# Software pipelining by tile of the attention output projection at the start of mix, on the vector, scalar and tensor engines

A Trainium2 kernel in raw Bass, reviewed for correctness before it was run.

## The reference

~~~python
import numpy as np
import jax
import jax.numpy as jnp
def _softmax(x, axis=-1):
    return jax.nn.softmax(x, axis=axis)
def _gelu(x):
    return jax.nn.gelu(x, approximate=True)
def _silu(x):
    return jax.nn.silu(x)
def _sigmoid(x):
    return jax.nn.sigmoid(x)
def _layernorm(x, axis=-1, eps=1e-05):
    m = jnp.mean(x, axis=axis, keepdims=True)
    v = jnp.var(x, axis=axis, keepdims=True)
    return (x - m) / jnp.sqrt(v + eps)
def _scatter_add(tgt, idx, src, axis=0):
    return tgt.at[idx].add(src)
def _segment_sum(src, seg, n):
    return jax.ops.segment_sum(src, seg, n)
kernel_name = 'mk_adj_ffn_d1_adj_r2_be3e5a'
def setup_inputs(seed: int=0):
    np.random.seed(seed)
    _w = jnp.asarray
    def _rec_inputs():
        import jax
        import jax.numpy as jnp
        _gk = jax.random.key(seed)
        x = -0.0005207 + 1.001 * jax.random.normal(jax.random.fold_in(_gk, 1), (3327, 256), jnp.float32)
        _a = jax.random.bernoulli(jax.random.fold_in(_gk, 2), 0.00120228, (3327, 3327))
        _a = jnp.logical_or(_a, jnp.swapaxes(_a, -1, -2))
        _a = jnp.logical_or(_a, jnp.eye(3327, dtype=bool))
        _af = _a.astype(jnp.float32)
        adj = _af
        return (x, adj)
    x, adj = _rec_inputs()
    def _L0_gnn_setup():
        import jax, jax.numpy as jnp
        import numpy as np
        N = 2048
        INPUT_DIM = 256
        KEY_DIM = 64
        OUT_DIM = 256
        N_HEADS = 8
        def _xavier_normal(key, shape, gain):
            fan_in, fan_out = (shape[-2], shape[-1])
            std = gain * (2.0 / (fan_in + fan_out)) ** 0.5
            return jax.random.normal(key, shape, dtype=jnp.float32) * std
        key = jax.random.key(seed)
        kx, ka, kk, kq, kv, ko = jax.random.split(key, 6)
        gain = 2.0 ** 0.5
        node_matrix = jax.random.normal(kx, (N, INPUT_DIM), dtype=jnp.float32)
        adjacency_matrix = jax.random.randint(ka, (N, N), 0, 2).astype(jnp.float32)
        Wks = _xavier_normal(kk, (N_HEADS, INPUT_DIM, KEY_DIM), gain)
        Wqs = _xavier_normal(kq, (N_HEADS, INPUT_DIM, KEY_DIM), gain)
        Wvs = _xavier_normal(kv, (N_HEADS, INPUT_DIM, KEY_DIM), gain)
        Wo = _xavier_normal(ko, (N_HEADS, KEY_DIM, OUT_DIM), gain)
        return {'node_matrix': node_matrix, 'adjacency_matrix': adjacency_matrix, 'Wks': Wks, 'Wqs': Wqs, 'Wvs': Wvs, 'Wo': Wo}
    _L0_gnn_all = _L0_gnn_setup()
    _L0_gnn_in = {k: v for k, v in _L0_gnn_all.items() if k in ('Wks', 'Wqs', 'Wvs', 'Wo')}
    del _L0_gnn_all
    def _L0_ffn_setup():
        import jax, jax.numpy as jnp
        import numpy as np
        E = 8
        TOP_K = 2
        D = 256
        H = 512
        B, S = (16, 2048)
        key = jax.random.key(seed)
        ks = jax.random.split(key, 10)
        sd = lambda fan_in: 1.0 / np.sqrt(fan_in)
        x = jax.random.normal(ks[0], (B, S, D), dtype=jnp.float32)
        gw1 = jax.random.uniform(ks[1], (D, D // 2), jnp.float32, -sd(D), sd(D))
        gb1 = jnp.zeros((D // 2,), jnp.float32)
        gw2 = jax.random.uniform(ks[2], (D // 2, E), jnp.float32, -sd(D // 2), sd(D // 2))
        gb2 = jnp.zeros((E,), jnp.float32)
        we1 = jax.random.uniform(ks[3], (E, D, H), jnp.float32, -sd(D), sd(D))
        be1 = jnp.zeros((E, H), jnp.float32)
        we2 = jax.random.uniform(ks[4], (E, H, D), jnp.float32, -sd(H), sd(H))
        be2 = jnp.zeros((E, D), jnp.float32)
        return {'x': x, 'gw1': gw1, 'gb1': gb1, 'gw2': gw2, 'gb2': gb2, 'we1': we1, 'be1': be1, 'we2': we2, 'be2': be2}
    _L0_ffn_all = _L0_ffn_setup()
    _L0_ffn_in = {k: v for k, v in _L0_ffn_all.items() if k in ('gw1', 'gb1', 'gw2', 'gb2', 'we1', 'be1', 'we2', 'be2')}
    del _L0_ffn_all
    return {'x': x, 'adj': adj, 'L0_gnn_Wks': _L0_gnn_in['Wks'], 'L0_gnn_Wqs': _L0_gnn_in['Wqs'], 'L0_gnn_Wvs': _L0_gnn_in['Wvs'], 'L0_gnn_Wo': _L0_gnn_in['Wo'], 'L0_ffn_gw1': _L0_ffn_in['gw1'], 'L0_ffn_gb1': _L0_ffn_in['gb1'], 'L0_ffn_gw2': _L0_ffn_in['gw2'], 'L0_ffn_gb2': _L0_ffn_in['gb2'], 'L0_ffn_we1': _L0_ffn_in['we1'], 'L0_ffn_be1': _L0_ffn_in['be1'], 'L0_ffn_we2': _L0_ffn_in['we2'], 'L0_ffn_be2': _L0_ffn_in['be2']}
def reference(x, adj, L0_gnn_Wks, L0_gnn_Wqs, L0_gnn_Wvs, L0_gnn_Wo, L0_ffn_gw1, L0_ffn_gb1, L0_ffn_gw2, L0_ffn_gb2, L0_ffn_we1, L0_ffn_be1, L0_ffn_we2, L0_ffn_be2):
    import jax
    import jax.numpy as jnp
    def _L0_gnn_ref(node_matrix, adjacency_matrix, Wks, Wqs, Wvs, Wo):
        import jax, jax.numpy as jnp
        import numpy as np
        N = 2048
        INPUT_DIM = 256
        KEY_DIM = 64
        OUT_DIM = 256
        N_HEADS = 8
        def _xavier_normal(key, shape, gain):
            fan_in, fan_out = (shape[-2], shape[-1])
            std = gain * (2.0 / (fan_in + fan_out)) ** 0.5
            return jax.random.normal(key, shape, dtype=jnp.float32) * std
        n = adjacency_matrix.shape[0]
        adj = jnp.maximum(adjacency_matrix, jnp.eye(n, dtype=adjacency_matrix.dtype))
        keys = jnp.einsum('nj,hjk->hnk', node_matrix, Wks)
        queries = jnp.einsum('nj,hjk->hnk', node_matrix, Wqs)
        values = jnp.einsum('nj,hjk->hnk', node_matrix, Wvs)
        key_dim = Wks.shape[-1]
        atts = jnp.einsum('hqk,hmk->hqm', queries, keys) / key_dim ** 0.5
        atts = atts - 1e+16 * (1.0 - adj)[None, :, :]
        atts = jax.nn.softmax(atts, axis=-1)
        return jnp.einsum('hqm,hmk,hko->qo', atts, values, Wo)
    def _L0_ffn_ref(x, gw1, gb1, gw2, gb2, we1, be1, we2, be2):
        import jax, jax.numpy as jnp
        import numpy as np
        E = 8
        TOP_K = 2
        D = 256
        H = 512
        B, S = (16, 2048)
        b, s, d = x.shape
        xf = x.reshape(-1, d)
        T = xf.shape[0]
        gate_logits = jax.nn.relu(xf @ gw1 + gb1) @ gw2 + gb2
        gate_weights = jax.nn.softmax(gate_logits, axis=-1)
        top_w, top_idx = jax.lax.top_k(gate_weights, TOP_K)
        top_w = jax.nn.softmax(top_w, axis=-1)
        combine = jnp.zeros((T, E), dtype=xf.dtype)
        combine = combine.at[jnp.arange(T)[:, None], top_idx].add(top_w)
        out = jnp.zeros_like(xf)
        for e in range(E):
            h = jax.nn.gelu(xf @ we1[e] + be1[e], approximate=False)
            y = h @ we2[e] + be2[e]
            out = out + combine[:, e:e + 1] * y
        return out.reshape(b, s, d)
    x = x + _L0_gnn_ref(_layernorm(x, axis=-1), adj, L0_gnn_Wks, L0_gnn_Wqs, L0_gnn_Wvs, L0_gnn_Wo)
    x = x + _L0_ffn_ref(_layernorm(x, axis=-1)[None], L0_ffn_gw1, L0_ffn_gb1, L0_ffn_gw2, L0_ffn_gb2, L0_ffn_we1, L0_ffn_be1, L0_ffn_we2, L0_ffn_be2)[0]
    return x
_drawn_inputs = setup_inputs
def setup_inputs(seed=0):
    import zlib
    import numpy as np
    out = dict(_drawn_inputs(seed))
    spreads = {'L0_ffn_gb1': (0.0, 0.423),
     'L0_ffn_gb2': (0.0, 0.277),
     'L0_ffn_be1': (0.0, 0.8),
     'L0_ffn_be2': (0.0, 0.422)}
    factors = {}
    for name, (base, spread) in spreads.items():
        noise = np.random.default_rng([zlib.crc32(name.encode()), seed]).standard_normal(out[name].shape)
        drawn = base * np.exp(spread * noise) if base else spread * noise
        out[name] = jnp.asarray(drawn.astype(out[name].dtype))
    for name, factor in factors.items():
        out[name] = (out[name] * factor).astype(out[name].dtype)
    return out
~~~

## The kernel before

This version passed the check below.

Parts that the change does not touch are left out, as marked.

~~~python
from contextlib import ExitStack
import concourse.bass as bass
from concourse import mybir
F32 = mybir.dt.float32
F16 = mybir.dt.float16
BF16 = mybir.dt.bfloat16
I32 = mybir.dt.int32
ALU = mybir.AluOpType
ACT = mybir.ActivationFunctionType
AX = mybir.AxisListType.X
P = 128
NODES = 3327
TILES = -(-NODES // P)
CHUNKS = TILES // 2
N = TILES * P
C = 2 * P
D = 256
KT = D // P
H, DK = 8, 64
PAIRS = H // 2
EPS = 1e-5
MASKED = 1e16
VW = 2 * DK + 1
E, HID = 8, 512
MT = HID // P
TOP = 2
BLOCKS = TOP * TILES + E
DEPTH = 4
assert BLOCKS % DEPTH == 0
TABLE = {"upper": P, "rows": P, "blocks": BLOCKS, "multiples": TILES, "uses": TOP * TILES, "row": 1, "spare": 1}
TABLES = sum(TABLE.values())
AT = H * DK // P
HI, LO = 0, 1
LOADS = ((0, 5), (5, 10), (10, CHUNKS))
GROUPS = [4, 3, 3, 3, 3, 3, 3, 4]
FIRST = [sum(GROUPS[:g]) for g in range(len(GROUPS))]
NG = len(GROUPS)
assert sum(GROUPS) == TILES and NG % 2 == 0
MAXCOLS = 512
MAXBLOCKS = -(-N // MAXCOLS)
PIECE = 2 * N // H
WITH_GROUP = {6: (2, range(0, 1)), 7: (2, range(1, 3)), 8: (2, range(3, 5)), 1: (1, range(5, 7)),
              2: (1, range(7, 9)), 3: (1, range(9, 11)), 4: (1, range(11, 13)), 5: (1, range(13, 14))}
assert 2 * MAXBLOCKS == 14
POOL_GROUPS = (3,)
DVE_GROUPS = tuple(g for g in range(NG) if g not in POOL_GROUPS)
RING = 2 * MAXBLOCKS + 2
assert RING % 2 == 0
def by_twos(eng, body):
    with eng.Fori(0, CHUNKS // 2) as two:
        for i in range(2):
            body(two * 2 + i, i)
def normalise(sems, src, stats, xT, ident, half, tps, small, loaded, rows_stored=None):
    moments, std, rstd, work = small
    xn, xh, xl = half
    s = sems
    def vector(v):
        for (first, end), sem in loaded:
            v.wait_ge(sem, 16)
            with v.Fori(first, end) as c:
                for u in range(2):
                    v.bn_stats(stats[:, c * 2 + u, :], src[:, c * 2 + u, :]).then_inc(s["stats"], 1)
        v.wait_ge(s["stats"], TILES)
        m0, q0, m1, q1 = (stats[:, :, i] for i in (1, 2, 4, 5))
        v.tensor_tensor(work[:, 1, :], m0, m1, ALU.add).then_inc(s["chain"], 1)
        v.tensor_tensor(work[:, 2, :], m0, m1, ALU.subtract).then_inc(s["chain"], 1)
        v.tensor_tensor(work[:, 3, :], q0, q1, ALU.add).then_inc(s["chain"], 1)
        v.wait_ge(s["chain"], 3)
# ... lines 69 to 87 left out
        def centre(c, i):
            v.wait_ge(s["xl"], c + 1)
            for u in range(2):
                v.tensor_scalar(xn[:, i, u, :], src[:, c * 2 + u, :], moments[:, bass.ds(c * 2 + u, 1)],
                                rstd[:, bass.ds(c * 2 + u, 1)], ALU.subtract, ALU.mult).then_inc(s["xn"], 1)
        def low(c, i):
            v.wait_ge(s["xh"], c + 1)
            v.tensor_tensor(xl[:, i], xn[:, i], xh[:, i], ALU.subtract).then_inc(s["xl"], 1)
        def body(c, i):
            centre(c + 1, 1 - i)
            low(c, i)
# ... lines 99 to 101 left out
    def scalar(a):
# ... lines 103 to 105 left out
        def high(c, i):
            a.wait_ge(s["xn"], c * 2 + 2)
            if rows_stored:
                a.wait_ge(rows_stored[i], (c - i) * 8 + 16)
            a.activation(xh[:, i], xn[:, i], ACT.Copy).then_inc(s["xh"], 1)
        def copy_out(c, i):
            a.wait_ge(s["tp"], c + 1)
            a.activation(xT32[:, :, bass.ds(c * P, P)], tps[i][:, :, :].bitcast(F32), ACT.Copy).then_inc(s["xT"], 1)
        def body(c, i):
            high(c + 1, 1 - i)
            copy_out(c, i)
# ... lines 117 to 119 left out
    def tensor(pe):
        def body(c, i):
            pe.wait_ge(s["xl"], c + 3)
            for u in range(2):
# ... lines 124 to 131 left out
def project(nc, x, adj, w_qk, w_v, eye, q_dram, K, K2, V, spare):
    with ExitStack() as ctx:
        def sb(name, shape, dt):
            return ctx.enter_context(nc.sbuf_tensor(name, shape, dt))
        def ps(name, shape, dt):
            return ctx.enter_context(nc.psum_tensor(name, shape, dt))
        def sem(name):
            return ctx.enter_context(nc.semaphore(name))
# ... lines 140 to 171 left out
        def _(sp):
# ... lines 173 to 181 left out
            def store_chunk(c):
                for half in range(2):
                    pairs, heads = slice(half * 2, half * 2 + 2), slice(half * 4, half * 4 + 4)
                    sp.wait_ge(qk_free, c * PAIRS + half * 2 + 4)
                    for part in (HI, LO):
                        sp.dma_start(q_dram[part, pairs, :, c, :].rearrange("a d n -> d a n"),
                                     qk[0:DK, part, pairs, :]).then_inc(stored[half][part], 16)
                        sp.dma_start(K[part * DK:(part + 1) * DK, heads, bass.ds(c * C, C)],
                                     qk[DK:P, part, pairs, :].rearrange("d p (a n) -> d (p a) n", a=2)).then_inc(stored[half][2 + part], 16)
            with sp.Fori(0, H) as c:
                store_chunk(c)
                sp.wait_ge(norm["xn"], TILES)
                sp.dma_start(spare[:, bass.ds(c * PIECE, PIECE)], adj[c]).then_inc(adj_in, 16)
            with sp.Fori(H, CHUNKS) as c:
# ... lines 196 to 201 left out
        def _(g):
# ... lines 203 to 208 left out
            g.wait_ge(w_hi, 2)
            g.tensor_tensor(wqk[:, LO], wqk32, wqk[:, HI], ALU.subtract).then_inc(w_lo, 1)
            g.tensor_tensor(wv[:, LO], wv32, wv[:, HI], ALU.subtract).then_inc(w_lo, 1)
        @block.vector
        def _(v):
# ... lines 214 to 218 left out
            with v.Fori(0, CHUNKS) as c:
                for pair in range(PAIRS):
                    v.wait_ge(qk_hi, c * PAIRS + pair + 1)
                    v.tensor_tensor(qk[:, LO, pair, :], qk_ps[:, pair % 2, :], qk[:, HI, pair, :],
                                    ALU.subtract).then_inc(qk_free, 1)
                for u in range(2):
                    v.wait_ge(v_hi, c * 2 + u + 1)
                    v.tensor_tensor(V[:, c * 2 + u, :, DK + 1:VW],
                                    v_ps[:, u, :].rearrange("p (h d) -> p h d", h=H),
                                    V[:, c * 2 + u, :, 0:DK], ALU.subtract).then_inc(v_free, 1)
        @block.scalar
        def _(a):
            a.wait_ge(w_loaded, 48)
            a.activation(ident[:, :], eye32[:, :], ACT.Copy).then_inc(w_hi, 1)
            a.wait_ge(split_in, 1)
            a.activation(wqk[:, HI], wqk32, ACT.Copy)
            a.activation(wv[:, HI], wv32, ACT.Copy).then_inc(w_hi, 1)
            scalar(a)
            with a.Fori(0, CHUNKS) as c:
                for pair in range(PAIRS):
                    a.wait_ge(qk_done, c * PAIRS + pair + 1)
                    for done in stored[pair // 2]:
                        a.wait_ge(done, 16 * (c + 1))
                    a.activation(qk[:, HI, pair, :], qk_ps[:, pair % 2, :], ACT.Copy).then_inc(qk_hi, 1)
                for u in range(2):
                    a.wait_ge(v_done, c * 2 + u + 1)
                    a.activation(V[:, c * 2 + u, :, 0:DK],
                                 v_ps[:, u, :].rearrange("p (h d) -> p h d", h=H), ACT.Copy).then_inc(v_hi, 1)
        @block.tensor
        def _(pe):
            pe.wait_ge(w_hi, 1)
            tensor(pe)
            pe.wait_ge(w_lo, 2)
            pe.wait_ge(norm["xT"], CHUNKS)
            with pe.Fori(0, CHUNKS) as c:
                for pair in range(PAIRS):
# ... lines 255 to 269 left out
def attend(nc, adj, adj_t, eye, q_dram, K, K2, V, spare, att_dram):
    with ExitStack() as ctx:
        def sb(name, shape, dt):
            return ctx.enter_context(nc.sbuf_tensor(name, shape, dt))
        def ps(name, shape, dt):
            return ctx.enter_context(nc.psum_tensor(name, shape, dt))
        def sem(name):
            return ctx.enter_context(nc.semaphore(name))
        masks = [sb("mask0", [P, 2, 2 * N], BF16)[:, :, :],
                 spare[:, :].bitcast(BF16).rearrange("p (a n) -> p a n", a=2)]
        Q = sb("Q", [P, 2, H, C], F16)
# ... lines 281 to 322 left out
        def _(sp):
# ... lines 324 to 331 left out
            def load_q2(u, pair, c):
                sp.dma_start(Q2[0:DK, u, :], q_dram[LO, pair, :, c, u * C:(u + 1) * C]).then_inc(q2_in[u], 16)
            def load_k2(u, pair):
                sp.dma_start(K2[0:DK, u, :], K[0:DK, pair * 2 + u, :]).then_inc(k2_in[u], 16)
# ... lines 336 to 344 left out
            def pair_of_steps(step, c, pair, parity, nxt, last):
# ... lines 346 to 364 left out
                sp.wait_ge(att_done, step + 4)
                sp.dma_start(att_dram[c, :, :, bass.ds(pair * 2 * DK, 2 * DK)], att[:, :, :]).then_inc(stored, 16)
            sp.sem_inc(stored, 16)
            over_pairs(sp, pair_of_steps)
# ... lines 369 to 371 left out
        def _(g):
            g.memset(neg[:, :, :], 0.0).then_inc(const_p, 1)
            g.memset(lift[:, :], -MASKED).then_inc(const_p, 1)
            def low_half(s, group):
                cols, i = GROUPS[group] * C, group % 2
                g.wait_ge(probs_done, s * NG + group + 3)
                g.tensor_tensor(prob_hl[:, i, LO, 0:cols], prob[:, i, 0:cols], prob_hl[:, i, HI, 0:cols],
                                ALU.subtract).then_inc(pool_lo_done, 1)
            def pair_of_steps(step, c, pair, parity, nxt, last):
                for u in range(2):
# ... lines 382 to 396 left out
        def _(v):
# ... lines 398 to 414 left out
            def low_half(s, g):
# ... lines 416 to 418 left out
                v.tensor_tensor(prob_hl[:, g % 2, LO, 0:cols], prob[:, g % 2, 0:cols], prob_hl[:, g % 2, HI, 0:cols],
                                ALU.subtract).then_inc(lo_done, 1)
            def invert(s, u):
                v.wait_ge(out_copied, s + 3)
# ... lines 423 to 469 left out
        def _(a):
            a.wait_ge(eye_in, 16)
            a.activation(ident[:, :], prob[:, 0, 0:P], ACT.Copy)
            a.activation(identb[:, :], prob[:, 0, 0:P], ACT.Copy).then_inc(const_a, 1)
            a.wait_ge(const_p, 2)
            def mask_piece(n, k, parity, turned):
# ... lines 476 to 478 left out
            def row_copy(n, u):
                for tile in range(2):
                    a.wait_ge(ring_full, n * RING + 2 * MAXBLOCKS + tile + 1)
                    a.activation(Q2[DK:P, u, tile * P:(tile + 1) * P], ring[DK:P, tile, 0:P],
                                 ACT.Copy).then_inc(row_done, 1)
            def exponents(s, g):
                n = s * NG + g
# ... lines 486 to 491 left out
            def copy_out(s, u):
                a.wait_ge(used, s * NG + NG + 2)
                a.wait_ge(att_done, s + 1)
                a.activation(out_sb[:, u, :, :], outp[:, u, :, 0:VW], ACT.Copy).then_inc(out_copied, 1)
            for turned in range(2):
                for i in range(H // 2):
# ... lines 498 to 610 left out
def mix(nc, x, att_dram, xn_dram, y_dram, table_values, w_o, gw1, gb1, gw2, gb2, we1, be1, we2, be2, eye, before, out):
    with ExitStack() as ctx:
        def sb(name, shape, dt):
            return ctx.enter_context(nc.sbuf_tensor(name, shape, dt))
        def ps(name, shape, dt):
            return ctx.enter_context(nc.psum_tensor(name, shape, dt))
        def sem(name):
            return ctx.enter_context(nc.semaphore(name))
# ... lines 619 to 688 left out
        zeros = sb("zeros", [P, D], F16)
        takenT = attT[:, 0, :].rearrange("p (i k n) -> p i k n", i=2, n=P)
        biased = attT[:, 1, :].bitcast(F32).rearrange("p (i d) -> p i d", i=2)
        hid, hid_hl = att, att_hl
        wo = smallw[:, :, 0:AT * D].rearrange("p a (k n) -> p a k n", k=AT)
        g1 = smallw[:, :, AT * D:AT * D + KT * P].rearrange("p a (k n) -> p a k n", k=KT)
        g2 = smallw[:, :, AT * D + KT * P:]
        att_tp = ps("att_tp", [P, 2, 2 * AT * P], F16)
        proj = ps("proj", [P, 2, 512], F32)
        tps = [ps(f"tpm{u}", [P, 2 * KT, 2 * P], F16) for u in range(2)]
        logit_ps = ps("logit_ps", [P, TILES, E], F32)
        count_ps = ps("count_ps", [P, 2, TILES, E], F32)
        relu_ps = proj
        map_ps = proj[:, 0, 0:4 * BLOCKS]
        taken_ps = [t[:, :, 0:P] for t in tps]
        hid_ps = att_tp[:, :, :].bitcast(F32)
        y_ps = proj
        norm = {k: sem("norm1_" + k) for k in ("stats", "moments", "chain", "std", "xn", "xh", "xl", "tp", "xT")}
        x_in, small_in, const_in = sem("x_in"), sem("small_in"), sem("const_in")
        stage_in, att_in = [sem("stage_in0"), sem("stage_in1")], [sem("att_in0"), sem("att_in1")]
        small_hi, small_lo, consts = sem("small_hi"), sem("small_lo"), sem("constsm")
        w_split, w_hi = sem("w_split"), sem("w_hi1")
        att_hi, att_lo, att_turned, att_t, proj_done, x1_done = (sem("att_hi"), sem("att_lo"), sem("att_turned"),
                                                                 sem("att_t"), sem("proj_done"), sem("x1_done"))
        relu_in, relu_hi, relu_lo, logit_done = sem("relu_in"), sem("relu_hi"), sem("relu_lo"), sem("logit_done")
        chain, exp_done, one_in = sem("gate_chain"), sem("exp_done"), sem("one_in")
        rows_stored = [sem("rows_stored0"), sem("rows_stored1")]
        spare_set, zeroed, y_in, all_stored = sem("spare_set"), sem("zeroed"), [sem("y_in0"), sem("y_in1")], sem("all_stored")
        tables_in, tables_half = sem("tables_in"), sem("tables_half")
        pick_done, counted, experts_done, sorted_done, mapped, node_done = (
            sem("pick_done"), sem("counted"), sem("experts_done"), sem("sorted_done"), sem("mapped"), sem("node_done"))
        taken_in = [sem(f"taken_in{u}") for u in range(DEPTH)]
        index_set, y_stored = sem("index_set"), [sem(f"y_stored{u}") for u in range(DEPTH)]
        turned, turned_copied, biased_done, summed = sem("turned"), sem("turned_copied"), sem("biased_done"), sem("summed")
        both, stored = sem("both"), sem("out_stored")
        hid_done, gelu_done, hid_hi, hid_lo, y_done, y_ready = (
            sem("hid_done"), sem("gelu_done"), sem("hid_hi"), sem("hid_lo"), sem("y_done"), sem("y_ready"))
        block = ctx.enter_context(nc.Block())
        vector, scalar, tensor = normalise(norm, x1, stats, xT, ident[:, :], (xn, xh, xl), tps,
                                           (moments, std, rstd, work), [], rows_stored)
        def table(name):
            names = list(TABLE)
            first = sum(TABLE[n] for n in names[:names.index(name)])
            return tables[:, first:first + TABLE[name]]
        def load_experts(engine, n, count):
            return [engine.value_load(experts_i[0:1, bass.ds(n + k, 1)], min_val=0, max_val=E - 1) for k in range(count)]
        def over_blocks(engine, blocks):
            blocks(0)
            with engine.Fori(1, BLOCKS // DEPTH - 1) as some:
                blocks(some * DEPTH)
            blocks(BLOCKS - DEPTH)
        @block.sync
        def _(sp):
            sp.dma_start(small32[:, 0:AT * D].rearrange("p (k n) -> p k n", k=AT), w_o).then_inc(small_in, 16)
            sp.dma_start(small32[:, AT * D:AT * D + KT * P].rearrange("p (k n) -> p k n", k=KT), gw1).then_inc(small_in, 16)
            sp.dma_start(small32[:, AT * D + KT * P:], gw2).then_inc(small_in, 16)
            sp.dma_start(eye32[:, :], eye).then_inc(small_in, 16)
            for u in range(2):
                sp.dma_start(att[:, u, :], att_dram[0, :, u, :]).then_inc(att_in[u], 16)
            sp.dma_start(x1[:, :, :], x.rearrange("(t p) d -> p t d", p=P)).then_inc(x_in, 16)
            sp.dma_start(tables[:, :], table_values).then_inc(tables_in, 16)
            sp.dma_start(gb1_sb[:, :], gb1).then_inc(const_in, 16)
            sp.dma_start(gb2_sb[:, :], gb2.to_broadcast([P, E])).then_inc(const_in, 16)
            sp.dma_start(be1_sb[:, :, :], be1).then_inc(const_in, 16)
            sp.dma_start(be2_sb[:, :, :].rearrange("p e d -> p (e d)"), be2.to_broadcast([P, E * D])).then_inc(const_in, 16)
            sp.dma_start(before_sb[:, :, :].rearrange("p e d -> p (e d)"), before.to_broadcast([P, E * E])).then_inc(const_in, 16)
            with sp.Fori(1, CHUNKS) as c:
                for u in range(2):
                    sp.wait_ge(att_lo, c * 2 + u - 1)
                    sp.dma_start(att[:, u, :], att_dram[c, :, u, :]).then_inc(att_in[u], 16)
            sp.wait_ge(zeroed, 1)
            sp.dma_start(xn_dram[N:N + P].rearrange("p (a n) -> p a n", a=2),
                         zeros[:, :].unsqueeze(1).to_broadcast([P, 2, D])).then_inc(spare_set, 16)
            for i in range(2):
                sp.sem_inc(rows_stored[i], 16)
            def store_rows(c, i):
                sp.wait_ge(norm["xl"], c + 3)
                sp.dma_start(xn_dram[bass.ds(c * C, C)].rearrange("(u p) n -> p u n", p=P),
                             rows[:, i].rearrange("p u a d -> p u (a d)")).then_inc(rows_stored[i], 16)
# ... lines 768 to 777 left out
            def store_sum(c, i):
                sp.wait_ge(summed, c + 3)
                sp.dma_start(out[bass.ds(c * C, C)].rearrange("(u p) d -> p u d", p=P),
                             x1[:, bass.ds(c * 2, 2), :]).then_inc(stored, 16)
            def last_pass(c, i):
                load_y(c + 1, 1 - i)
# ... lines 784 to 789 left out
        def _(g):
# ... lines 791 to 800 left out
            def split(e, u, nth):
# ... lines 802 to 804 left out
                g.wait_ge(w_hi, e + 1)
                g.tensor_tensor(w1[:, LO, e], stage1[:, u], w1[:, HI, e], ALU.subtract)
                g.tensor_tensor(w2[:, LO, e], stage2[:, u], w2[:, HI, e], ALU.subtract).then_inc(w_split, 1)
            with g.Fori(0, E // 2 - 1) as two:
                for u in range(2):
                    split(two * 2 + u, u, two)
# ... lines 811 to 822 left out
            def take_rows(u):
                g.indirect_dma_start(taken[u], None, xn_dram[:, :],
                                     bass.IndirectOffsetOnAxis(ap=source[u][:, :], axis=0)).then_inc(taken_in[u], 16)
            for n in range(DEPTH):
                take(n, n)
                g.wait_ge(index_set, n + 1)
                take_rows(n)
            def put_block(n, u, indices):
# ... lines 831 to 835 left out
                    g.nop(nofuse=True)
                    take_rows(u)
                if not isinstance(n, int) or n >= DEPTH:
                    g.wait_ge(y_stored[u], (n - u) * (16 // DEPTH))
                g.tensor_copy(target[u][:, :], target_i[:, bass.ds(n, 1)]).then_inc(index_set, 1)
                g.wait_ge(index_set, indices + (2 if more else 1))
                g.wait_ge(y_ready, n + 1)
                g.nop(nofuse=True)
                g.indirect_dma_start(y_dram[:, :], bass.IndirectOffsetOnAxis(ap=target[u][:, :], axis=0), y[u],
                                     None).then_inc(y_stored[u], 16)
            for u in range(DEPTH):
                put_block(u, u, DEPTH + 2 * u)
            with g.Fori(1, BLOCKS // DEPTH - 1) as four:
                for u in range(DEPTH):
                    put_block(four * DEPTH + u, u, (four * DEPTH + u) * 2 + DEPTH)
            for u in range(DEPTH):
                put_block(BLOCKS - DEPTH + u, u, DEPTH + 2 * (BLOCKS - DEPTH) + u)
            for u in range(DEPTH):
                g.wait_ge(y_stored[u], 16 * BLOCKS // DEPTH)
            g.sem_inc(all_stored, 1)
        @block.vector
        def _(v):
            v.wait_ge(small_hi, 1)
            v.tensor_tensor(smallw[:, LO, :], small32[:, :], smallw[:, HI, :], ALU.subtract).then_inc(small_lo, 1)
            with v.Fori(0, CHUNKS) as c:
                for u in range(2):
                    v.wait_ge(att_hi, c * 2 + u + 1)
                    v.tensor_tensor(att_hl[:, u, LO, :], att[:, u, :], att_hl[:, u, HI, :], ALU.subtract).then_inc(att_lo, 1)
                for u in range(2):
                    t = c * 2 + u
                    if u == 0:
                        v.wait_ge(x_in, 16)
                    v.wait_ge(proj_done, t + 1)
                    v.tensor_tensor(x1[:, t, :], proj[:, u, 0:D], x1[:, t, :], ALU.add).then_inc(x1_done, 1)
                    v.wait_ge(x1_done, t + 1)
                    v.bn_stats(stats[:, t, :], x1[:, t, :]).then_inc(norm["stats"], 1)
            vector(v)
            v.wait_ge(const_in, 80)
            with v.Fori(0, CHUNKS) as c:
                for u in range(2):
                    v.wait_ge(relu_hi, c * 2 + u + 1)
                    v.tensor_tensor(relu_hl[:, u, LO, :], relu[:, u, :], relu_hl[:, u, HI, :], ALU.subtract).then_inc(relu_lo, 1)
            steps = [0]
            def link(ins):
                steps[0] += 1
                ins.then_inc(chain, 1)
                v.wait_ge(chain, steps[0])
            def over_experts(row):
                return row.unsqueeze(2).to_broadcast([P, TILES, E])
            v.wait_ge(logit_done, TILES)
            link(v.tensor_tensor(logits[:, :, :], logit_ps[:, :, :], gb2_sb[:, :].unsqueeze(1).to_broadcast([P, TILES, E]), ALU.add))
            link(v.tensor_reduce(gmax[:, 0, :], logits[:, :, :], AX, ALU.max))
            link(v.tensor_tensor(logits[:, :, :], logits[:, :, :], over_experts(gmax[:, 0, :]), ALU.subtract))
            v.wait_ge(exp_done, 1)
            link(v.tensor_reduce(gmax[:, 1, :], gate[:, :, :], AX, ALU.add))
            link(v.reciprocal(gmax[:, 2, :], gmax[:, 1, :]))
            link(v.tensor_tensor(gate[:, :, :], gate[:, :, :], over_experts(gmax[:, 2, :]), ALU.mult))
            v.wait_ge(rows_stored[0], 16 * (2 + CHUNKS // 2))
            v.wait_ge(rows_stored[1], 16 * (1 + CHUNKS // 2))
            this = gate[:, :, :].unsqueeze(3).to_broadcast([P, TILES, E, E])
# ... lines 896 to 902 left out
            link(v.tensor_reduce(gmax[:, 0, :], gate[:, :, :], AX, ALU.max))
            link(v.tensor_tensor(logits[:, :, :], gate[:, :, :], over_experts(gmax[:, 0, :]), ALU.subtract))
            v.wait_ge(exp_done, 2)
            link(v.tensor_tensor(comb[:, :, :], gate[:, :, :], pick[:, :, :], ALU.mult))
# ... lines 907 to 935 left out
            link(v.tensor_scalar(weight_hl[:, HI], weight[:, :], 1.0, None, ALU.mult))
            link(v.tensor_tensor(weight_hl[:, LO], weight[:, :], weight_hl[:, HI], ALU.subtract))
            link(v.tensor_copy(place_i[:, :], place[:, :]))
            link(v.tensor_scalar(row_i[:, :], place_i[:, :], P - 1, None, ALU.bitwise_and))
            link(v.tensor_copy(row[:, :], row_i[:, :]))
            link(v.tensor_tensor(column[:, :], place[:, :], row[:, :], ALU.subtract))
            link(v.tensor_scalar(column[:, :], column[:, :], 1.0 / P, None, ALU.mult))
            USES = TOP * TILES
# ... lines 944 to 949 left out
            link(v.tensor_scalar(facts[:, :, 1], is_block[:, :, :], table("row"), None, ALU.mult))
            for part in (HI, LO):
                link(v.tensor_tensor(facts[:, :, 2 + part], is_block[:, :, :],
                                     weight_hl[:, part].unsqueeze(2).to_broadcast([P, USES, BLOCKS]), ALU.mult))
            v.sem_inc(sorted_done, 1)
            v.wait_ge(mapped, 1)
# ... lines 956 to 969 left out
            def low_half(n, u):
                v.wait_ge(hid_hi, n + 1)
                v.tensor_tensor(hid_hl[:, u, LO, :], hid[:, u, :], hid_hl[:, u, HI, :], ALU.subtract).then_inc(hid_lo, 1)
            def weigh(n, u, e):
                i = u % 2
# ... lines 975 to 980 left out
            def blocks(n):
                experts = load_experts(v, n, DEPTH)
                for u in range(DEPTH):
                    if not isinstance(n, int) or n + u + 1 < BLOCKS:
                        low_half(n + u + 1, (u + 1) % 2)
                    weigh(n + u, u, experts[u])
            v.sem_inc(hid_lo, 2)
            v.sem_inc(biased_done, 2)
            low_half(0, 0)
            over_blocks(v, blocks)
            def add_outputs(c, i):
                v.wait_ge(y_in[i], (c - i) * 16 + 32)
                a = x1[:, bass.ds(c * 2, 2), :]
                v.tensor_tensor(y_back[:, i, 0], y_back[:, i, 0], y_back[:, i, 1], ALU.add).then_inc(both, 1)
                v.wait_ge(both, c + 1)
                v.tensor_tensor(a, a, y_back[:, i, 0], ALU.add).then_inc(summed, 1)
            v.sem_inc(summed, 2)
            by_twos(v, add_outputs)
            add_outputs(CHUNKS - 1, 0)
        @block.scalar
        def _(a):
            a.wait_ge(small_in, 64)
            a.activation(ident[:, :], eye32[:, :], ACT.Copy)
            a.activation(smallw[:, HI, :], small32[:, :], ACT.Copy).then_inc(small_hi, 1)
            with a.Fori(0, CHUNKS) as c:
                for u in range(2):
                    a.wait_ge(att_in[u], 16 * (c + 1))
                    a.activation(att_hl[:, u, HI, :], att[:, u, :], ACT.Copy).then_inc(att_hi, 1)
                for u in range(2):
                    a.wait_ge(att_turned, c * 2 + u + 1)
                    a.activation(attT[:, u, :].bitcast(F32), att_tp[:, u, :].bitcast(F32), ACT.Copy).then_inc(att_t, 1)
            scalar(a)
            a.wait_ge(const_in, 80)
            with a.Fori(0, CHUNKS) as c:
                for u in range(2):
                    a.wait_ge(relu_in, c * 2 + u + 1)
                    a.activation(relu[:, u, :], relu_ps[:, u, 0:P], ACT.Relu, bias=gb1_sb[:, 0:1])
                    a.activation(relu_hl[:, u, HI, :], relu_ps[:, u, 0:P], ACT.Relu, bias=gb1_sb[:, 0:1]).then_inc(relu_hi, 1)
            a.wait_ge(chain, 3)
            a.activation(gate[:, :, :], logits[:, :, :], ACT.Exp).then_inc(exp_done, 1)
            a.wait_ge(chain, 14)
            a.activation(gate[:, :, :], logits[:, :, :], ACT.Exp).then_inc(exp_done, 1)
            a.wait_ge(tables_in, 16)
            a.activation(upper[:, :], table("upper"), ACT.Copy).then_inc(tables_half, 1)
            a.wait_ge(experts_done, 1)
            def copy_turned(n, u):
                a.wait_ge(turned, n + 1)
                a.activation(takenT[:, u].bitcast(F32), taken_ps[u].bitcast(F32), ACT.Copy).then_inc(turned_copied, 1)
            def gelus(n, u, e):
                a.wait_ge(hid_done, n + 1)
                a.wait_ge(hid_lo, n + 1)
                for m in range(MT):
                    ins = a.activation(hid[:, u, m * P:(m + 1) * P], hid_ps[:, u, m * P:(m + 1) * P], ACT.Gelu,
                                       bias=be1_sb[:, e, m:m + 1])
                ins.then_inc(gelu_done, 1)
                a.wait_ge(gelu_done, n + 1)
                a.wait_ge(y_done, n + 1)
                a.activation(hid_hl[:, u, HI, :], hid[:, u, :], ACT.Copy).then_inc(hid_hi, 1)
            experts = load_experts(a, 0, 2)
            for n in range(3):
                copy_turned(n, n % 2)
                if n < 2:
                    gelus(n, n, experts[n])
            def blocks(n):
                there = DEPTH if not isinstance(n, int) else min(DEPTH, BLOCKS - 2 - n)
                experts = load_experts(a, n + 2, there)
                for u in range(there):
                    gelus(n + u + 2, u % 2, experts[u])
                    if not isinstance(n, int) or n + u + 3 < BLOCKS:
                        copy_turned(n + u + 3, (u + 1) % 2)
            over_blocks(a, blocks)
        @block.tensor
        def _(pe):
            TERMS = ((HI, HI), (LO, HI), (HI, LO))
            pe.wait_ge(small_lo, 1)
            with pe.Fori(0, CHUNKS) as c:
                for u in range(2):
                    pe.wait_ge(att_lo, c * 2 + u + 1)
                    for part in (HI, LO):
                        for k in range(AT):
                            i = part * AT + k
                            last = pe.transpose(att_tp[:, u, i * P:(i + 1) * P], att_hl[:, u, part, k * P:(k + 1) * P],
                                                ident[:, :])
                    last.then_inc(att_turned, 1)
                for u in range(2):
                    pe.wait_ge(att_t, c * 2 + u + 1)
                    for n, (ap, wp, k) in enumerate((ap, wp, k) for k in range(AT) for ap, wp in TERMS):
                        i = ap * AT + k
                        last = pe.matmul(proj[:, u, 0:D], attT[:, u, i * P:(i + 1) * P], wo[:, wp, k, :],
                                         start=(n == 0), stop=(n == 3 * AT - 1))
                    last.then_inc(proj_done, 1)
            tensor(pe)
            pe.wait_ge(norm["xT"], CHUNKS)
            with pe.Fori(0, CHUNKS) as c:
                for u in range(2):
                    for n, (wp, xp, k) in enumerate((wp, xp, k) for k in range(KT) for wp, xp in TERMS):
                        last = pe.matmul(relu_ps[:, u, 0:P], g1[:, wp, k, :], xT[:, xp * KT + k, bass.ds(c * C + u * P, P)],
                                         start=(n == 0), stop=(n == 3 * KT - 1))
                    last.then_inc(relu_in, 1)
                for u in range(2):
                    pe.wait_ge(relu_lo, c * 2 + u + 1)
                    for n, (rp, wp) in enumerate(TERMS):
                        last = pe.matmul(logit_ps[:, c * 2 + u, :], relu_hl[:, u, rp, :], g2[:, wp, :],
                                         start=(n == 0), stop=(n == 2))
                    last.then_inc(logit_done, 1)
            pe.wait_ge(pick_done, 1)
            pe.wait_ge(consts, 1)
            pe.wait_ge(tables_half, 1)
            earlier, in_tile = count_ps[:, 0], count_ps[:, 1]
            pe.matmul(earlier, upper[:, :], pick16[:, :, :], start=True, stop=False, skip_group_check=True)
            pe.matmul(in_tile, ones[:, :], pick16[:, :, :], start=False, stop=True, skip_group_check=True)
            for back in range(1, TILES):
                last = pe.matmul(earlier[:, back:, :], ones[:, :], pick16[:, 0:TILES - back, :], start=False,
                                 stop=(back == TILES - 1), skip_group_check=True)
            last.then_inc(counted, 1)
# ... lines 1096 to 1100 left out
            def turn(n, u):
                pe.wait_ge(taken_in[u], (n - u) * (16 // DEPTH) + 16)
                for part in (HI, LO):
                    for k in range(KT):
                        last = pe.transpose(taken_ps[u % 2][:, part * KT + k, :],
                                            taken[u][:, part * D + k * P:part * D + (k + 1) * P], ident[:, :])
                last.then_inc(turned, 1)
            def first(n, i, e):
                pe.wait_ge(turned_copied, n + 1)
                for m in range(MT):
                    for j, (wp, xp, k) in enumerate((wp, xp, k) for k in range(KT) for wp, xp in ((HI, HI), (HI, LO), (LO, HI))):
                        last = pe.matmul(hid_ps[:, i, m * P:(m + 1) * P], w1[:, wp, e, k, m * P:(m + 1) * P],
                                         takenT[:, i, xp * KT + k, :], start=(j == 0), stop=(j == 3 * KT - 1))
                last.then_inc(hid_done, 1)
            def second(n, i, e):
                pe.wait_ge(hid_lo, n + 3)
                pe.wait_ge(biased_done, n + 1)
                for j, (hp, wp, k) in enumerate((hp, wp, k) for k in range(MT) for hp, wp in ((HI, HI), (HI, LO), (LO, HI))):
                    last = pe.matmul(y_ps[:, i, 0:D], hid_hl[:, i, hp, k * P:(k + 1) * P], w2[:, wp, e, k, :],
                                     start=(j == 0), stop=(j == 3 * MT - 1))
                last.then_inc(y_done, 1)
# ... lines 1122 to 1147 left out
def gat_moe(nc, x, adj, adj_t, w_qk, w_v, w_o, gw1, gb1, gw2, gb2, we1, be1, we2, be2, eye, before, table_values, out):
    q_dram = nc.dram_tensor("q_dram", [2, PAIRS, DK, CHUNKS, 2 * C], F16, kind="Internal").ap()
    att_dram = nc.dram_tensor("att_dram", [CHUNKS, P, 2, H * DK], F32, kind="Internal").ap()
    with (nc.sbuf_tensor("K", [P, H, N], F16) as K, nc.sbuf_tensor("K2", [P, 2, N], F16) as K2,
          nc.sbuf_tensor("V", [P, TILES, H, VW], F16) as V, nc.sbuf_tensor("spare", [P, 2 * N], F32) as spare):
        project(nc, x, adj, w_qk, w_v, eye, q_dram, K, K2, V, spare)
        attend(nc, adj, adj_t, eye, q_dram, K, K2, V, spare, att_dram)
    xn_dram = nc.dram_tensor("xn_dram", [N + P, 2 * D], F16, kind="Internal").ap()
    y_dram = nc.dram_tensor("y_dram", [TOP * N + BLOCKS * P, D], F32, kind="Internal").ap()
    mix(nc, x, att_dram, xn_dram, y_dram, table_values, w_o, gw1, gb1, gw2, gb2, we1, be1, we2, be2, eye, before, out)
def kernel(**inputs):
# ... lines 1159 to 1191 left out
    for name, a in arrays.items():
        a = np.ascontiguousarray(a)
        feeds[f"in_{name}"] = a
        args.append(nc.dram_tensor(f"in_{name}", a.shape, mybir.dt.from_np(a.dtype), kind="ExternalInput").ap())
    out = nc.dram_tensor("out", (N, D), F32, kind="ExternalOutput").ap()
# ... lines 1197 to 1201 left out
~~~

## The change

The projection phase of `mix` worked chunk by chunk: two tiles were split and transposed, then the same two were projected, so the engines waited for each other inside every chunk. The change moves to single tiles and staggers the stages. The tensor engine turns tile t+1 before it projects tile t, the scalar engine rounds tile t+1 before it copies the turned tile t, and the vector engine runs its low halves two tiles ahead of the residual add. A helper `over_tiles` drives the steady state on the scalar and tensor engines, with short prologues and epilogues around it and the same double buffers as before.

~~~diff
--- before.py
+++ after.py
@@ -736,8 +736,13 @@
             blocks(0)
             with engine.Fori(1, BLOCKS // DEPTH - 1) as some:
                 blocks(some * DEPTH)
             blocks(BLOCKS - DEPTH)
+        def over_tiles(engine, body):
+            with engine.Fori(0, CHUNKS - 1) as c:
+                for u in range(2):
+                    body(c * 2 + u, u)
+            body(TILES - 2, 0)
         @block.sync
         def _(sp):
             sp.dma_start(small32[:, 0:AT * D].rearrange("p (k n) -> p k n", k=AT), w_o).then_inc(small_in, 16)
             sp.dma_start(small32[:, AT * D:AT * D + KT * P].rearrange("p (k n) -> p k n", k=KT), gw1).then_inc(small_in, 16)
@@ -856,20 +861,25 @@
         @block.vector
         def _(v):
             v.wait_ge(small_hi, 1)
             v.tensor_tensor(smallw[:, LO, :], small32[:, :], smallw[:, HI, :], ALU.subtract).then_inc(small_lo, 1)
-            with v.Fori(0, CHUNKS) as c:
-                for u in range(2):
-                    v.wait_ge(att_hi, c * 2 + u + 1)
-                    v.tensor_tensor(att_hl[:, u, LO, :], att[:, u, :], att_hl[:, u, HI, :], ALU.subtract).then_inc(att_lo, 1)
-                for u in range(2):
-                    t = c * 2 + u
-                    if u == 0:
-                        v.wait_ge(x_in, 16)
-                    v.wait_ge(proj_done, t + 1)
-                    v.tensor_tensor(x1[:, t, :], proj[:, u, 0:D], x1[:, t, :], ALU.add).then_inc(x1_done, 1)
-                    v.wait_ge(x1_done, t + 1)
-                    v.bn_stats(stats[:, t, :], x1[:, t, :]).then_inc(norm["stats"], 1)
+            v.wait_ge(x_in, 16)
+            def att_low(t, u):
+                v.wait_ge(att_hi, t + 1)
+                v.tensor_tensor(att_hl[:, u, LO, :], att[:, u, :], att_hl[:, u, HI, :], ALU.subtract).then_inc(att_lo, 1)
+            def add_projection(t, u):
+                v.wait_ge(proj_done, t + 1)
+                v.tensor_tensor(x1[:, t, :], proj[:, u, 0:D], x1[:, t, :], ALU.add).then_inc(x1_done, 1)
+                v.wait_ge(x1_done, t + 1)
+                v.bn_stats(stats[:, t, :], x1[:, t, :]).then_inc(norm["stats"], 1)
+            for t in range(2):
+                att_low(t, t)
+            with v.Fori(0, CHUNKS - 1) as c:
+                for u in range(2):
+                    att_low(c * 2 + u + 2, u)
+                    add_projection(c * 2 + u, u)
+            for u in range(2):
+                add_projection(TILES - 2 + u, u)
             vector(v)
             v.wait_ge(const_in, 80)
             with v.Fori(0, CHUNKS) as c:
                 for u in range(2):
@@ -1001,15 +1011,20 @@
         def _(a):
             a.wait_ge(small_in, 64)
             a.activation(ident[:, :], eye32[:, :], ACT.Copy)
             a.activation(smallw[:, HI, :], small32[:, :], ACT.Copy).then_inc(small_hi, 1)
-            with a.Fori(0, CHUNKS) as c:
-                for u in range(2):
-                    a.wait_ge(att_in[u], 16 * (c + 1))
-                    a.activation(att_hl[:, u, HI, :], att[:, u, :], ACT.Copy).then_inc(att_hi, 1)
-                for u in range(2):
-                    a.wait_ge(att_turned, c * 2 + u + 1)
-                    a.activation(attT[:, u, :].bitcast(F32), att_tp[:, u, :].bitcast(F32), ACT.Copy).then_inc(att_t, 1)
+            def att_high(t, u):
+                a.wait_ge(att_in[u], (t - u) * 8 + 16)
+                a.activation(att_hl[:, u, HI, :], att[:, u, :], ACT.Copy).then_inc(att_hi, 1)
+            def copy_att_turned(t, u):
+                a.wait_ge(att_turned, t + 1)
+                a.activation(attT[:, u, :].bitcast(F32), att_tp[:, u, :].bitcast(F32), ACT.Copy).then_inc(att_t, 1)
+            def project_tile(t, u):
+                att_high(t + 1, 1 - u)
+                copy_att_turned(t, u)
+            att_high(0, 0)
+            over_tiles(a, project_tile)
+            copy_att_turned(TILES - 1, 1)
             scalar(a)
             a.wait_ge(const_in, 80)
             with a.Fori(0, CHUNKS) as c:
                 for u in range(2):
@@ -1052,24 +1067,29 @@
         @block.tensor
         def _(pe):
             TERMS = ((HI, HI), (LO, HI), (HI, LO))
             pe.wait_ge(small_lo, 1)
-            with pe.Fori(0, CHUNKS) as c:
-                for u in range(2):
-                    pe.wait_ge(att_lo, c * 2 + u + 1)
-                    for part in (HI, LO):
-                        for k in range(AT):
-                            i = part * AT + k
-                            last = pe.transpose(att_tp[:, u, i * P:(i + 1) * P], att_hl[:, u, part, k * P:(k + 1) * P],
-                                                ident[:, :])
-                    last.then_inc(att_turned, 1)
-                for u in range(2):
-                    pe.wait_ge(att_t, c * 2 + u + 1)
-                    for n, (ap, wp, k) in enumerate((ap, wp, k) for k in range(AT) for ap, wp in TERMS):
-                        i = ap * AT + k
-                        last = pe.matmul(proj[:, u, 0:D], attT[:, u, i * P:(i + 1) * P], wo[:, wp, k, :],
-                                         start=(n == 0), stop=(n == 3 * AT - 1))
-                    last.then_inc(proj_done, 1)
+            def turn_att(t, u):
+                pe.wait_ge(att_lo, t + 1)
+                for part in (HI, LO):
+                    for k in range(AT):
+                        i = part * AT + k
+                        last = pe.transpose(att_tp[:, u, i * P:(i + 1) * P], att_hl[:, u, part, k * P:(k + 1) * P],
+                                            ident[:, :])
+                last.then_inc(att_turned, 1)
+            def project_att(t, u):
+                pe.wait_ge(att_t, t + 1)
+                for n, (ap, wp, k) in enumerate((ap, wp, k) for k in range(AT) for ap, wp in TERMS):
+                    i = ap * AT + k
+                    last = pe.matmul(proj[:, u, 0:D], attT[:, u, i * P:(i + 1) * P], wo[:, wp, k, :],
+                                     start=(n == 0), stop=(n == 3 * AT - 1))
+                last.then_inc(proj_done, 1)
+            def project_tile(t, u):
+                turn_att(t + 1, 1 - u)
+                project_att(t, u)
+            turn_att(0, 0)
+            over_tiles(pe, project_tile)
+            project_att(TILES - 1, 1)
             tensor(pe)
             pe.wait_ge(norm["xT"], CHUNKS)
             with pe.Fori(0, CHUNKS) as c:
                 for u in range(2):
~~~

## The check

The check is the build for the chip, then a run in the instruction-level simulator with its race detector on. The run must end, and the outputs must be finite and agree with the reference within bounds. The ways it can end:

A. it passes
B. a data race: two accesses to the same memory (SBUF, PSUM or DRAM) that nothing orders, a PSUM bank conflict among them
C. a semaphore race: a wait that different increments can meet, or an increment or clear that is not ordered with a wait and can change what the wait sees
D. deadlock or hang: instructions wait on each other for ever, whether the build finds the cycle, the simulator stops, or the run times out
E. NaN or inf turns up in an output or on the way
F. wrong values: finite, but they differ from the reference by more than the check allows
G. a read of memory that was never written or still holds another tile's data, or an access out of bounds
H. the build refuses the kernel: no space, an operand or instruction that the hardware rules do not allow, or a check of the builder such as low-precision accumulation
I. the chip stops the program with an error

## The review, before the run

Sizes: TILES = 26 and CHUNKS = 13. `over_tiles` runs t = 0..23 in the loop and t = 24 outside it, and the scalar and tensor engines add tile 25 by hand. Tile t uses slot u = t % 2 of `att`, `att_hl`, `att_tp`, `attT` and `proj`.

**Counts.** `att_hi`, `att_lo`, `att_turned`, `att_t`, `proj_done` and `x1_done` each receive 26 increments from one engine. The wait `att_in[u] >= (t - u) * 8 + 16` gives 16(c+1) for t = 2c+u, as before. `stats` still gets 26 increments, which `vector(v)` needs.

**att.** The sync engine reloads slot u for chunk c at `att_lo >= c*2+u-1`, when tile 2(c-1)+u has been split. The scalar read precedes that through `att_hi`. Safe.

**att_hl.** `att_high(t+1)` overwrites tile t-1. The scalar engine has already passed `copy_att_turned(t-1)`, which waits for `att_turned >= t`, so the transposes of t-1 are done. The vector LO write of the same slot follows `att_hi`. Safe.

**att_tp.** Each slot is 1024 F16 values, one 2 KiB bank. `turn_att(t)` follows `project_att(t-2)`, which waited for `att_t >= t-1`. Safe, and the bank being filled differs from the bank being copied.

**attT.** `copy_att_turned(t)` waits for turn t. That turn is issued after `project_att(t-2)` on the tensor engine, and matmuls complete in order. Safe; the old code relied on the same order.

**Deadlock.** `att_low(t+2)` needs `att_high(t+2)`, which needs only turn t and the reload of `att`. `turn_att(t+1)` needs `att_low(t+1)`, which needs only `add_projection(t-2)` before it. Every dependency points backwards. Moving the `x_in` wait to the front is harmless, since that load depends on nothing here.

**proj.** This deserves the least trust, because `project_att` has no wait on `x1_done`. It writes `proj[:, u, 0:D]`, which `add_projection(t-2)` reads, and its only own wait is `att_t >= t+1`. The protection is indirect. In `project_tile(t)`, `turn_att(t+1)` runs first and waits for `att_lo >= t+2`. The vector order is `att_low(t+2)`, `add_projection(t)`, so `att_low(t+1)` follows `add_projection(t-2)`, whose add is complete by its `x1_done` wait. The order therefore comes from turning the next tile.

- t = 24: `turn_att(25)` waits for `att_lo >= 26`. `att_low(25)` runs in vector iteration 23, after `add_projection(22)`. Slot 0 is safe.
- t = 25: `project_att(TILES - 1, 1)` stands alone, with no `turn_att(26)`. The strongest vector wait the tensor engine has seen is still `att_lo >= 26`. Vector iteration 23 is `att_low(25)` and then `add_projection(23)`, so the increment fires before `proj[:, 1]` is read for tile 23.
- The other route is `att_t >= 26`, from `copy_att_turned(25)`. The scalar engine waits only for `att_turned` and `att_in` there. The last `att_in` load itself waits for `att_lo >= 24`. Neither covers `add_projection(23)`.

So the first matmul of tile 25 writes bank 1 of `proj` with no order against the vector read of tile 23 in the same bank. The old loop had this order: `att_lo` for chunk 12 came after both adds of chunk 11.

In time the read probably comes first, because 8 transposes, 12 matmuls and a scalar copy lie between. Values would then be right, but a detector that follows ordering should report it. The PSUM page of the Trainium skill also says that a matmul write and a vector read in one bank and quadrant must be kept apart by semaphores, since the hardware does not arbitrate.

**Build, shapes, numerics.** The arithmetic and matmul order per tile are unchanged. The integer indices in the epilogues give the same shapes. Later reuse of `proj` as `relu_ps` comes after `norm["xT"]`, so after all adds.

Chances: A 8%, B 86%, C 1%, D 1%, E 0.5%, F 1%, G 1%, H 1%, I 0.5%.

Forecast: B

## The result

The version failed with a data race.

~~~text
PsumBankConflict: PSUM bank conflict (core 0): PE WRITE(proj) and the earlier DVE READ(proj) both use PSUM bank 3, partitions 0-31, and nothing orders them: the earlier instruction is DVE instruction #4237 and engine PE is only synchronized with DVE instructions through #4236. Two engines may not access one 2048-byte PSUM bank within the same 32-partition quadrant at the same time, reads included and whether or not their bytes overlap (here partitions 0-127 on DVE and 0-127 on PE): the bank is one single-ported RAM per partition and the hardware does not arbitrate. On trn2 the NEFF runs to completion and NRT reports TRAINIUM_NC_ERROR_TYPE_PSUM_COLLISION (NRT_EXEC_COMPLETED_WITH_ERR, code 1004), a colliding read can return corrupted data and a colliding Activation or DVE write is mostly dropped; measured for every pairing of a PE write, an Activation read or write and a DVE read or write in one block, clean across quadrants and across banks. Order the two with a semaphore wait, or put them on different banks. (neuron-cc's scheduler fences such pairs, in a pass concourse does not run; Tile serializes the accesses to each PSUM bank.)
Prior Instruction I-10817 : DVE TensorTensor out=[dt.float32@x1_set:R[DVE_tmp_10822][[6656, 128], [1, 256]]] in=[dt.float32@proj_set+512:[[1024, 128], [1, 256]], dt.float32@x1_set:R[DVE_tmp_10822][[6656, 128], [1, 256]]] op=AluOpType.add  update:S[x1_done]++1
Current Instruction I-12251 :  PE Matmult wait:S[att_t]>=26 out=[dt.float32@proj_set+512:[[1024, 128], [1, 256]]] in=[dt.float16@smallw_set:[[2576, 128], [1, 256]], dt.float16@attT_set+1024:[[2048, 128], [1, 128]]] start_tensor_calc=True stop_tensor_calc=False tile_size=(128, 128) tile_position=(0, 0) 
~~~

## The repair

A later version passed the same check. Against the failing version:

~~~diff
--- before.py
+++ after.py
@@ -1082,18 +1082,19 @@
                     i = ap * AT + k
                     last = pe.matmul(proj[:, u, 0:D], attT[:, u, i * P:(i + 1) * P], wo[:, wp, k, :],
                                      start=(n == 0), stop=(n == 3 * AT - 1))
                 last.then_inc(proj_done, 1)
             def project_tile(t, u):
                 turn_att(t + 1, 1 - u)
                 project_att(t, u)
             turn_att(0, 0)
             over_tiles(pe, project_tile)
+            pe.wait_ge(x1_done, TILES - 2)
             project_att(TILES - 1, 1)
             tensor(pe)
             pe.wait_ge(norm["xT"], CHUNKS)
             with pe.Fori(0, CHUNKS) as c:
                 for u in range(2):
                     for n, (wp, xp, k) in enumerate((wp, xp, k) for k in range(KT) for wp, xp in TERMS):
                         last = pe.matmul(relu_ps[:, u, 0:P], g1[:, wp, k, :], xT[:, xp * KT + k, bass.ds(c * C + u * P, P)],
                                          start=(n == 0), stop=(n == 3 * KT - 1))
                     last.then_inc(relu_in, 1)
~~~

## Why

**The fault.** The change staggered three engines, and the order that protects `proj` became a side effect of turning the next tile. The last tile has no next tile. Tile t writes `proj[:, t % 2]` in `project_att(t, u)`, whose only wait is `pe.wait_ge(att_t, t + 1)`. The same slot is read two tiles earlier by `v.tensor_tensor(x1[:, t, :], proj[:, u, 0:D], x1[:, t, :], ALU.add)`.

In steady state the order holds indirectly:

- On the tensor engine, `project_tile(t, u)` issues `turn_att(t + 1, 1 - u)` before `project_att(t, u)`. That turn waits for `att_lo >= t + 2`, the increment of `att_low(t+1)`.
- On the vector engine, each half-trip is `att_low(c * 2 + u + 2, u)` and then `add_projection(c * 2 + u, u)`. So `att_low(t+1)` follows `add_projection(t-2)`, which has passed its own `x1_done` wait.

**The tail.** TILES is 26 and CHUNKS is 13, so the vector loop runs c = 0..11. At c = 11, u = 1 it issues `att_low(25)` and then `add_projection(23)`. On the tensor engine, `over_tiles` ends with tile 24, whose `turn_att(25)` waits for `att_lo >= 26`. That value is raised by `att_low(25)`, one step before the add of tile 23. Then `project_att(TILES - 1, 1)` runs without a further turn.

Its wait `att_t >= 26` comes from the scalar engine's copy of tile 25. That copy knows the vector engine through `att_turned >= 26`, whose turn waited for the same `att_lo >= 26`, and through the `att` reloads. The reload for tile 25 waits for `att_lo >= 24`, which is earlier still. Nothing orders the add of tile 23 before the matmul of tile 25.

**The message.** The current instruction is a matmul with `wait:S[att_t]>=26` and output `proj_set+512`, which is slot 1. The prior one is a DVE add that reads `proj_set+512` and updates `x1_done`. Its `x1` address sits in a register, as inside the loop. The tensor engine is "only synchronized with DVE instructions through #4236", and the reader is #4237. That one-instruction gap fits `att_low(25)` followed by the add of tile 23.

In the old loop, the low halves of chunk 12 came after both adds of chunk 11, so `att_lo >= 26` implied that both had been done.

**The repair.** It is one line, `pe.wait_ge(x1_done, TILES - 2)`, placed before `project_att(TILES - 1, 1)`. `x1_done` rises once per add and the increment sits on the add itself, so 24 means that tiles 0 to 23 have been added. The tensor engine therefore waits for exactly the read that was open.

This cures the fault rather than silencing the check, because the wait orders the write after the completion of the read. It adds no cycle: the add of tile 23 needs `proj_done >= 24` and `att_low(25)`, and neither depends on projecting tile 25. The later version passed.

The loop body needed no line, since the turn of the next tile covers tiles up to 24. The earlier `x_in` wait, the `att_in[u]` arithmetic, the scalar staging and the epilogue shapes have nothing to do with the fault.

A wait on `x1_done >= t - 1` inside `project_att` for t >= 2 would state the dependency directly for every tile. That form was not run.

**Not settled.** The message shows missing order, not the times of the two accesses. Whether they would overlap in any real run is not shown.

## On a chip

It can do harm if the timing lets the two meet. The PSUM page of the Trainium skill says that a matmul write and a VectorE access on one bank and quadrant at once raise a collision error, and that the colliding read can return wrong data; the tool message says the same. The code puts 8 transposes, 12 matmuls and a scalar copy in between, so the read would probably finish first, but no run shows the timing on a chip.

## The review in hindsight

The review was right, in the letter, the buffer and the tile. The deciding step was to ask what actually protects `proj` once `project_att` was seen to have no wait on `x1_done`. It then carried the indirect chain through the last two tiles with numbers.

The line "`project_att(TILES - 1, 1)` stands alone, with no `turn_att(26)`" is the point where the steady-state argument stops. The review then placed `att_low(25)` before `add_projection(23)` in vector order, and closed the remaining route through `att_t`, `att_in` and `att_lo >= 24`. The gap between #4236 and #4237 in the message fits that placement.

It also judged that values would probably come out right and that the ordering check would object. The result agrees about the check; nothing shown tests the values.

## What to carry to other kernels

When a loop is staggered, list for each double-buffered PSUM slot which wait proves that its last reader is done, and note whether that wait belongs to the writer or to a neighbouring stage. Where it belongs to a neighbouring stage, check the epilogue separately, because that stage may be missing there. Compare the exact increment that the wait sees with the reader's place in its engine's order: being one instruction short is enough for a bank conflict. The semaphore that the reader itself raises is the direct thing to wait on.
